# A change to a kernel

A Trainium2 kernel in Tile for eight cores. Each change is traced through the code before it is run; then its result is given, and at the end why.

## The inputs

From the reference program:

~~~python
kernel_name = 'mk_seq_preln_d1_jaxref_r8_f33dcc'
~~~

The reference program's inputs, by name, type and shape, before any split over the cores:

~~~text
L0_attn_X: bfloat16 [1, 2048, 256]
L0_attn_ln_g: bfloat16 [256]
L0_attn_ln_b: bfloat16 [256]
L0_attn_Wq: bfloat16 [256, 256]
L0_attn_bq: bfloat16 [256]
L0_attn_Wk: bfloat16 [256, 256]
L0_attn_bk: bfloat16 [256]
L0_attn_Wv: bfloat16 [256, 256]
L0_attn_bv: bfloat16 [256]
L0_attn_Wo: bfloat16 [256, 256]
L0_attn_bo: bfloat16 [256]
L0_ffn_SU_ug: bfloat16 [256]
L0_ffn_SU_dp: bfloat16 [1024]
L0_ffn_Wscale_ug: bfloat16 [2048]
L0_ffn_Wscale_dp: bfloat16 [256]
L0_ffn_W_up: bfloat16 [1024, 256]
L0_ffn_W_gate: bfloat16 [1024, 256]
L0_ffn_W_down: bfloat16 [256, 1024]
~~~

## The kernel

This version passes the check below.

~~~python
import itertools
import numpy as np
import ml_dtypes
import concourse.bass as bass
from concourse import mybir
dt = mybir.dt
AF = mybir.ActivationFunctionType
ALU = mybir.AluOpType
AX = mybir.AxisListType
BF, F32, I32 = dt.bfloat16, dt.float32, dt.int32
G = [list(range(8))]
NEG = -1.0e9
EPS = 1e-5
MARGIN = 280.0
KEYS = 64
PACE = 220
LMAX = 1e30
def _had(n):
    h = np.array([[1.0]], np.float32)
    while h.shape[0] < n:
        h = np.block([[h, h], [h, -h]])
    return h
def _blk(a):
    return a.reshape(2, 128, 256).transpose(1, 0, 2).reshape(128, 512)
_CW = {}
NC0 = 128 * 3 + 2
def _consts():
    p = np.arange(128)
    tri = np.where(p[:, None] > p[None, :], NEG, 0.0)
    hm = np.zeros((128, 2), np.float32)
    for h in range(2):
        for o in (0, 64):
            hm[o + 16 * h:o + 16 * h + 16, h] = 1.0
            hm[o + 32 + h, h] = 1.0
    half = np.concatenate([np.eye(128)[:, 64 * (r % 2):64 * (r % 2) + 64] for r in range(8)], 1)
    parts = [
        ("ident", np.eye(128)),
        ("tri", tri),
        ("maskq", np.concatenate([tri.T[:, 0:64]] * 2, 1)),
        ("hm", hm),
        ("maskf", tri.T),
        ("H", _blk(_had(256) / 16.0)),
        ("Hp", _had(128)),
        ("Hn", -_had(128)),
        ("half", half),
    ]
    off = 0
    for n, a in parts:
        _CW[n] = (off, off + a.shape[1])
        off += a.shape[1]
    return np.concatenate([a for _, a in parts], 1).astype(np.float32).astype(ml_dtypes.bfloat16)
def input_shard_spec():
    ax = ("core_a", "core_b", "hbm")
    return {
        "L0_attn_Wq": (None, ax),
        "L0_attn_Wk": (None, ax),
        "L0_attn_Wv": (None, ax),
        "L0_attn_bq": (ax,),
        "L0_attn_bk": (ax,),
        "L0_attn_bv": (ax,),
        "L0_ffn_W_up": (ax, None),
        "L0_ffn_W_gate": (ax, None),
        "L0_ffn_W_down": (ax, None),
        "L0_ffn_Wscale_dp": (ax,),
    }
def kernel(tc, ins, outs):
    nc = tc.nc
    V, A, T, P, SY = nc.vector, nc.scalar, nc.tensor, nc.gpsimd, nc.sync
    I = {k.split("_", 1)[1]: v for k, v in ins.items()}
    out = outs[0]
    cdram = nc.inline_tensor(_consts(), name="consts")
    ncw = cdram.shape[1] - 512
    eng = mybir.EngineType
    with (
        tc.tile_pool(name="sb", bufs=1) as sb,
        tc.tile_pool(name="wk", bufs=2) as wk,
        tc.tile_pool(name="pp", bufs=5) as pp,
        tc.tile_pool(name="psS", bufs=2, space=bass.MemoryType.PSUM) as psS,
        tc.tile_pool(name="psA", bufs=1, space=bass.MemoryType.PSUM) as psA,
        tc.tile_pool(name="psM", bufs=3, space=bass.MemoryType.PSUM) as psM,
    ):
        def m(shape, d, name):
            return psM.tile(shape, d, name=name, tag="m")
        def cc(n, a=None, b=None):
            o, e = _CW[n]
            return cst[:, o + (a or 0): (e if b is None else o + b)]
        def gather(dst, src):
            with tc.collective(replica_groups=G, shared_outs=[dst], sems=1) as cl:
                (r,) = cl.sems
                inc = cl.remote_dma_broadcast_einops(dst, src, remote_sem=r, repeat="R p f -> S p R f")
                cl.wait_inc(r, inc, acquire=[dst])
        xs = sb.tile([128, 2, 256], BF, name="xs")
        xr = I["attn_X"][0].rearrange("(c r j) d -> r c j d", c=4, r=8)
        cst = sb.tile([128, ncw], BF, name="cst")
        gb = sb.tile([128, 2, 2], BF, name="gb")
        wraw = sb.tile([128, 3, 2, 32], BF, name="wraw")
        braw = sb.tile([1, 3, 32], BF, name="braw")
        with tc.manual_schedule(engines={eng.SP, eng.Activation}):
            pid = SY.partition_id()
            for t in range(2):
                SY.dma_start(xs[:, t, :], xr[bass.ds(pid, 1), 2 * t:2 * t + 2].rearrange("r c j d -> (r c) j d"))
            A.dma_start(cst[:, 0:NC0], cdram[:, 0:NC0])
            A.dma_start(gb[:, 0, :], I["attn_ln_g"].rearrange("(k p) -> p k", p=128))
            A.dma_start(gb[:, 1, :], I["attn_ln_b"].rearrange("(k p) -> p k", p=128))
            for i, n in ((1, "k"), (0, "q")):
                A.dma_start(wraw[:, i], I[f"attn_W{n}"].rearrange("(k p) c -> p k c", p=128))
            wsu = sb.tile([128, 2, 1], BF, name="wsu")
            wn = sb.tile([128, 2, 256], BF, name="wn")
            wsd = sb.tile([32, 1], BF, name="wsd")
            wd = sb.tile([32, 1024], BF, name="wd")
            su = sb.tile([128, 2], BF, name="su")
            sd = sb.tile([128, 8], BF, name="sd")
            x4 = sb.tile([64, 2, 256], BF, name="x4")
            bob = sb.tile([128, 256], BF, name="bob")
            wo = sb.tile([128, 2, 256], BF, name="wo")
            wqk = sb.tile([128, 2, 128], BF, name="wqk")
            brow = sb.tile([1, 128], BF, name="brow")
            hs = sb.tile([128, 64], BF, name="hs")
            SY.dma_start(wsu[:], I["ffn_Wscale_ug"].rearrange("(g r p) -> p g r", g=2, r=8)[:, :, bass.ds(pid, 1)])
            SY.dma_start(wn[:, 0, :], I["ffn_W_up"][:, :])
            SY.dma_start(wn[:, 1, :], I["ffn_W_gate"][:, :])
            SY.dma_start(wsd[:], I["ffn_Wscale_dp"].rearrange("(p o) -> p o", o=1))
            SY.dma_start(wd[:], I["ffn_W_down"][:, :])
            for i, n in ((1, "k"), (0, "q"), (2, "v")):
                SY.dma_start(braw[:, i, :], I[f"attn_b{n}"].rearrange("(o c) -> o c", o=1))
            SY.dma_start(cst[:, NC0:ncw], cdram[:, NC0:ncw])
            SY.dma_start(wraw[:, 2], I["attn_Wv"].rearrange("(k p) c -> p k c", p=128))
            SY.dma_start(su[:], I["ffn_SU_ug"].rearrange("(k p) -> p k", p=128))
            SY.dma_start(sd[:], I["ffn_SU_dp"].rearrange("(k p) -> p k", p=128))
            SY.dma_start(bob[:], I["attn_bo"].rearrange("(o d) -> o d", o=1).to_broadcast([128, 256]))
            SY.dma_start(x4[:].unsqueeze(1), xr[bass.ds(pid, 1), 2:4].rearrange("r c j d -> j r c d"))
            SY.dma_start(hs[:].unsqueeze(1), cdram[:, ncw:ncw + 512].rearrange("p (r n) -> p r n", r=8)[:, bass.ds(pid, 1), :])
            SY.dma_start(wo[:], I["attn_Wo"].rearrange("(k p) d -> p k d", p=128))
        warm = sb.tile([128, 512], BF, name="warm")
        onesr = sb.tile([1, 128], BF, name="onesr")
        onec = sb.tile([128, 1], BF, name="onec")
        gbf = sb.tile([128, 2, 2], F32, name="gbf")
        bcol = sb.tile([128, 3], F32, name="bcol")
        hmf = sb.tile([128, 2], F32, name="hmf")
        bvb = sb.tile([128, 32], F32, name="bvb")
        nb = sb.tile([128, 2, 256], BF, name="nb")
        xnT = sb.tile([128, 2, 2, 2, 64], BF, name="xnT")
        xa = [sb.tile([128, 8, 2, 64], BF, name=f"xa{c}") for c in range(2)]
        xa23 = sb.tile([128, 8, 2, 2, 64], BF, name="xa23")
        mhalf = sb.tile([128, 1], F32, name="mhalf")
        qT = [sb.tile([128, 512], BF, name=f"qT{c}") for c in range(4)]
        kT = [sb.tile([128, 2, 512], BF, name=f"kT{c}") for c in range(4)]
        va = [sb.tile([128, 4, 2, 32], BF, name=f"va{c}") for c in range(4)]
        cm = [sb.tile([128, 4, 128], BF, name=f"cm{c}") for c in range(4)]
        kz = sb.tile([128, 2, KEYS], BF, name="kz")
        xb01 = sb.tile([128, 256], F32, name="xb01")
        xb = sb.tile([64, 2, 256], F32, name="xb")
        flg = sb.tile([128, 4, 8], F32, name="flg")
        ans = [sb.tile([128, 8, 32], BF, name=f"an{c}") for c in range(4)]
        rcv = [sb.tile([128, 8, 32], BF, name=f"rcv{c}") for c in range(4)]
        fl = sb.tile([128, 2], BF, name="fl")
        flall = sb.tile([128, 8, 2], BF, name="flall")
        wall = sb.tile([128, 8, 768], BF, name="wall")
        oall = {c: sb.tile([128 if c == 0 else 64, 8, 256], BF, name=f"oall{c}") for c in (0, 2)}
        oal = sb.tile([64, 8, 2, 128], BF, name="oal")
        def tok(c, k):
            return xa[c][:, :, k, :] if c < 2 else xa23[:, :, c - 2, k, :]
        def clear(c):
            P.memset(va[c][:], 0.0)
            P.memset(va[c][:, :, :, 16:17], 1.0)
            P.memset(cm[c][:], 0.0)
        mvs = [sb.tile([128, 2], F32, name=f"mv{t}") for t in range(2)]
        rss = [sb.tile([128, 1], F32, name=f"rs{t}") for t in range(2)]
        def stats(t):
            st = wk.tile([128, 6], F32, name="st")
            V.bn_stats(st[:], xs[:, t, :])
            V.bn_aggr(mvs[t][:], st[:])
            ve = wk.tile([128, 1], F32, name="ve")
            V.tensor_scalar(ve[:], mvs[t][:, 1:2], 1.0 + EPS, EPS * EPS, ALU.mult, ALU.add)
            P.tensor_tensor(rss[t][:], ve[:], mhalf[:], ALU.pow)
        def own(t):
            V.tensor_scalar(nb[:, t, :], xs[:, t, :], mvs[t][:, 0:1], rss[t][:], ALU.subtract, ALU.mult)
            if t == 0:
                V.tensor_copy(gbf[:], gb[:])
            pt = m([128, 2, 2, 64], BF, "pt")
            for k in range(2):
                T.transpose(pt[:, k].rearrange("p c n -> p (c n)"), nb[:, t, 128 * k:128 * k + 128], cc("ident"))
            for k in range(2):
                V.tensor_scalar(xnT[:, t, :, k, :], pt[:, k], gbf[:, 0, k:k + 1], gbf[:, 1, k:k + 1], ALU.mult, ALU.add)
            if t == 0:
                with tc.collective(replica_groups=G, shared_outs=[xa[0][:], xa[1][:]], sems=2) as cl:
                    for c in range(2):
                        inc = cl.remote_dma_broadcast_einops(
                            xa[c][:].rearrange("p R k n -> p R (k n)"), xnT[:, 0, c].rearrange("p k n -> p (k n)"),
                            remote_sem=cl.sems[c], repeat="R p f -> S p R f")
                    for c in range(2):
                        cl.wait_inc(cl.sems[c], inc, acquire=[xa[c][:]])
            else:
                gather(xa23[:].rearrange("p R c k n -> p R (c k n)"), xnT[:, 1].rearrange("p c k n -> p (c k n)"))
        def biases():
            pb_ = m([128, 33], F32, "pbias")
            T.matmul(pb_[:, 0:1], lhsT=brow[:], rhs=onesr[:, 0:1], start=True, stop=True)
            T.matmul(pb_[:, 1:33], lhsT=onesr[:], rhs=braw[:, 2, :], start=True, stop=True)
            V.tensor_copy(bcol[:, 0:1], pb_[:, 0:1])
            V.tensor_scalar(bcol[:, 1:3], hmf[:], pb_[:, 0:1], None, ALU.mult)
            V.tensor_copy(bvb[:], pb_[:, 1:33])
        def proj(c):
            p = m([128, 512], F32, "pj")
            for k in range(2):
                T.matmul(p[:], lhsT=wqk[:, k, :], rhs=tok(c, k), start=k == 0, stop=k == 1)
            return p
        def evac_kz(p):
            for h in range(2):
                A.activation(kz[0:64, h], p[64:128, 0:KEYS], AF.Identity, bias=bcol[64:128, 1 + h:2 + h], scale=hmf[64:128, h:h + 1])
        def evac_k(c, p, e=None):
            for h in range(2):
                if e is A:
                    A.activation(kT[c][0:64, h], p[64:128], AF.Identity, bias=bcol[64:128, 1 + h:2 + h], scale=hmf[64:128, h:h + 1])
                else:
                    V.tensor_scalar(kT[c][0:64, h], p[64:128], hmf[64:128, h:h + 1], bcol[64:128, 1 + h:2 + h], ALU.mult, ALU.add)
        def evac_q(c, p):
            V.tensor_scalar(qT[c][:], p[:], bcol[:, 0:1], None, ALU.add)
        def proj_max(c):
            mx = wk.tile([128, 4, 2], F32, name="mx")
            pm = m([128, 4, 2, KEYS], F32, "pm")
            for j in range(4):
                first = c == 0 and j == 0
                T.matmul(pm[:, j], lhsT=qT[c][:, 128 * j:128 * j + 128], rhs=kz[:], start=True, stop=not first)
                if first:
                    T.matmul(pm[:, j].rearrange("p h n -> p (h n)"), lhsT=cc("ident"), rhs=cc("maskq"), start=False, stop=True)
            V.tensor_reduce(mx[:], pm[:], axis=AX.X, op=ALU.max)
            set_shift(c, mx)
        def set_shift(c, mx):
            V.tensor_scalar(cm[c][:, :, 32:34], mx[:], -1.0, -MARGIN, ALU.mult, ALU.add)
        def proj_shift(c, split=False):
            if split:
                ps = psS.tile([128, 4, 128], F32, name="ps0", tag="S")
            else:
                ps = m([128, 4, 128], F32, "ps")
            for j in range(4):
                T.matmul(ps[:, j, :], lhsT=cm[c][:, j, :], rhs=cc("ident"), start=True, stop=True)
            pf = ps[32:64].rearrange("p j n -> p (j n)")
            if split:
                V.tensor_copy(qT[c][32:64, 0:256], pf[:, 0:256])
                A.copy(qT[c][32:64, 256:512], pf[:, 256:512])
            else:
                V.tensor_copy(qT[c][32:64], pf)
        def project(c):
            for k in range(2):
                yield 262, 0
                if k == 0:
                    p = m([128, 512], F32, "pj")
                T.matmul(p[:], lhsT=wqk[:, k, :], rhs=tok(c, k), start=k == 0, stop=k == 1)
            evac_q(c, p)
            yield 270, 1
            proj_max(c)
            yield 270, 2
            proj_shift(c)
            evac_k(c, p)
            yield from values(c)
        def values(c):
            for j in range(4):
                if j % 2 == 0:
                    yield 210, 0
                if j == 0:
                    pv = m([128, 4, 32], F32, "pv")
                for e in range(2):
                    po = pv[64 * e:64 * e + 64, j, :]
                    for k in range(2):
                        T.matmul(po, lhsT=tok(c, k)[:, 2 * j + e, :],
                                 rhs=wraw[:, 2, k, :], start=k == 0, stop=k == 1)
            V.tensor_tensor(va[c][:, :, :, 0:16], pv[:].rearrange("p j (h r) -> p j h r", h=2),
                            bvb[:].rearrange("p (h r) -> p h r", h=2).unsqueeze(1).to_broadcast([128, 4, 2, 16]), ALU.add)
        accs, Ss, prs, done = {}, {}, {}, {}
        def span(c, kb):
            return max(0, 128 * (kb - 4 * c))
        def scores(c, kb):
            kc, kj, q0, diag = kb // 4, kb % 4, span(c, kb), kb == 15
            S = Ss[c, kb] = psS.tile([128, 2, 512], F32, name="S", tag="S")
            for h in range(2):
                T.matmul(S[:, h, q0:512], lhsT=kT[kc][:, h, 128 * kj:128 * kj + 128], rhs=qT[c][:, q0:512],
                         start=True, stop=not diag)
                if diag:
                    T.matmul(S[:, h, q0:q0 + 128], lhsT=cc("ident"), rhs=cc("tri"), start=False, stop=True)
        def exps(c, kb):
            q0 = span(c, kb)
            pr = prs[c, kb] = pp.tile([128, 2, 512], BF, name="pr")
            A.activation(pr[:, :, q0:512], Ss.pop((c, kb))[:, :, q0:512], AF.Exp, scale=0.25)
            if 4 * c <= kb < 15:
                P.affine_select(out=pr[:, :, q0:q0 + 128], in_=pr[:, :, q0:q0 + 128], pattern=[[0, 2], [1, 128]],
                                compare_op=ALU.is_ge, fill=zero, base=0, channel_multiplier=-1)
        def av(c, kb):
            kc, kj = kb // 4, kb % 4
            if kb == 0:
                accs[c] = psA.tile([128, 4, 2, 17], F32, name="acc", tag="acc")
                T.matmul(accs[c][:].rearrange("p j h r -> p (j h r)"), lhsT=warm[:, 0:128], rhs=warm[:, 0:136], start=True, stop=True)
            pr = prs.pop((c, kb))
            for j in range(max(0, kb - 4 * c), 4):
                for h in range(2):
                    T.matmul(accs[c][:, j, h, :], lhsT=pr[:, h, 128 * j:128 * j + 128], rhs=va[kc][:, kj, h, 0:17],
                             start=False, stop=True, skip_group_check=True)
            done[c] = done.get(c, 0) + 1
            if done[c] == 4 * c + 4:
                rl = wk.tile([128, 4, 2], F32, name="rl")
                V.reciprocal(rl[:], accs[c][:, :, :, 16])
                for e in range(2):
                    V.tensor_tensor(ans[c][:].rearrange("p (j e) (h r) -> p j e h r", e=2, h=2)[:, :, e], accs[c][:, :, :, 0:16],
                                    rl[:].unsqueeze(3).to_broadcast([128, 4, 2, 16]), ALU.mult)
                V.tensor_scalar(flg[:, c].rearrange("p (s h) -> p s h", h=2), accs[c][:, :, :, 16], LMAX, None, ALU.is_le)
                send(c)
        def send(c):
            with tc.collective(replica_groups=G, shared_outs=[rcv[c][:]], sems=1) as cl:
                (r,) = cl.sems
                inc = cl.remote_dma_broadcast_einops(rcv[c][:], ans[c][:], remote_sem=r, rearrange="R p S f -> S p R f")
                cl.wait_inc(r, inc, acquire=[rcv[c][:]])
        def own_flags():
            V.tensor_reduce(fl[:, 0:1], flg[:].rearrange("p c s -> p (c s)"), axis=AX.X, op=ALU.min)
            V.tensor_copy(fl[:, 1:2], fl[:, 0:1])
        wsuf = sb.tile([128, 2, 1], F32, name="wsuf")
        suf = sb.tile([128, 2], F32, name="suf")
        wdf = sb.tile([32, 1], F32, name="wdf")
        wsc = sb.tile([128, 2, 256], BF, name="wsc")
        wds = sb.tile([32, 1024], BF, name="wds")
        wT = sb.tile([128, 2, 256], BF, name="wT")
        wdt = sb.tile([128, 8, 32], BF, name="wdt")
        mine = sb.tile([128, 768], BF, name="mine")
        def prep_scale():
            A.copy(wsuf[:], wsu[:])
            for g in range(2):
                A.activation(wsc[:, g, :], wn[:, g, :], AF.Copy, scale=wsuf[:, g, :])
            A.mul(wdf[:], wsd[:], 1.0 / 32)
            A.activation(wds[:], wd[:], AF.Copy, scale=wdf[:])
        def prep_up():
            pw = m([128, 2, 2, 128], BF, "pw")
            for k in range(2):
                for g in range(2):
                    T.transpose(pw[:, k, g, :], wsc[:, g, 128 * k:128 * k + 128], cc("ident"))
            V.tensor_copy(wT[:], pw[:].rearrange("p k g n -> p k (g n)"))
        def prep_down():
            pd = m([128, 8, 32], BF, "pd")
            for j in range(8):
                T.transpose(pd[:, j, :], wds[:, 128 * j:128 * j + 128], cc("ident")[0:32, 0:32])
            V.tensor_copy(wdt[:], pd[:])
        def prep_hup():
            ph1 = m([128, 2, 256], F32, "ph1")
            for k in range(2):
                for j in range(2):
                    T.matmul(ph1[:, k, :], lhsT=cc("H", 256 * j + 128 * k, 256 * j + 128 * k + 128), rhs=wT[:, j, :],
                             start=j == 0, stop=j == 1)
            for k in range(2):
                V.tensor_scalar(mine[:, 256 * k:256 * k + 256], ph1[:, k, :], suf[:, k:k + 1], None, ALU.mult)
        def hdown():
            for lo in range(0, 8, 2):
                yield 300, 0
                if lo == 0:
                    ph = m([128, 8, 32], F32, "ph")
                prep_hdown(ph, lo, lo + 2)
        def prep_hdown(ph, lo, hi):
            h8 = _had(8)
            for i in range(lo, hi):
                for j in range(8):
                    T.matmul(ph[:, i, :], lhsT=cc("Hp" if h8[i, j] > 0 else "Hn"), rhs=wdt[:, j, :],
                             start=j == 0, stop=j == 7)
            if hi == 8:
                V.tensor_tensor(mine[:, 512:768].rearrange("p (i o) -> p i o", i=8), ph[:],
                                sd[:].unsqueeze(2).to_broadcast([128, 8, 32]), ALU.mult)
        def gate_up(dst, c0, lo, hi, u):
            for i in range(lo, hi):
                for k in range(2):
                    T.matmul(dst[:, i - lo, :], lhsT=wall[:, i, 256 * k + c0:256 * k + c0 + 128], rhs=u[:, k, :],
                             start=k == 0, stop=k == 1)
        def down(po, zs, lo, hi):
            for i in range(lo, hi):
                T.matmul(po[:], lhsT=zs[:, i - lo, :], rhs=wall[:, :, 512 + 32 * i:544 + 32 * i], start=i == 0, stop=i == 7)
        def tail(cs, last):
            nt, c = 64 * len(cs), cs[0]
            hot = heat if last else (lambda n: None)
            res = xb01[:] if c == 0 else xb[:, c - 2, :]
            yield 70 * len(cs), 0
            pa = m([128, 2, nt], F32, "pa")
            for k in range(2):
                for e, ce in enumerate(cs):
                    T.matmul(pa[:, k, 64 * e:64 * e + 64], lhsT=rcv[ce][:, 4 * k:4 * k + 4, :].rearrange("p r f -> p (r f)"),
                             rhs=hs[:], start=True, stop=True)
            aT = wk.tile([128, 2, nt], BF, name="aT")
            V.tensor_copy(aT[:], pa[:])
            yield 262, 1
            px = m([nt, 256], F32, "px")
            for k in range(2):
                T.matmul(px[:], lhsT=aT[:, k, :], rhs=wo[:, k, :], start=k == 0, stop=k == 1)
            x2 = wk.tile([nt, 256], F32, name="x2")
            V.tensor_tensor(x2[:], px[:], res, ALU.add)
            st = wk.tile([nt, 6], F32, name="st2")
            V.bn_stats(st[:], x2[:])
            mv = wk.tile([nt, 2], F32, name="mv2")
            V.bn_aggr(mv[:], st[:])
            rs = wk.tile([nt, 1], F32, name="rs2")
            ve = wk.tile([nt, 1], F32, name="ve2")
            V.tensor_scalar(ve[:], mv[:, 1:2], EPS, None, ALU.add)
            yield 0, 2
            P.tensor_tensor(rs[:], ve[:], mhalf[0:nt, :], ALU.pow)
            if last:
                gather(flall[:], fl[:])
            yield 0, 1
            n = wk.tile([nt, 256], BF, name="n")
            V.tensor_scalar(n[:], x2[:], mv[:, 0:1], rs[:], ALU.subtract, ALU.mult)
            yield 70 * len(cs), 1
            hot(6)
            pn = m([128, 2, nt], BF, "pn")
            for k in range(2):
                T.transpose(pn[:, k, :], n[:, 128 * k:128 * k + 128], cc("ident")[0:nt, 0:nt])
            u = wk.tile([128, 2, nt], BF, name="u")
            V.tensor_copy(u[:], pn[:])
            if last:
                pgs = [psS.tile([128, 4, 64], F32, name=f"pgl{f}", tag="S") for f in range(2)]
                pus = [m([128, 4, 64], F32, f"pul{f}") for f in range(2)]
                sil = [wk.tile([128, 4, 64], BF, name=f"sil{f}") for f in range(2)]
                z = [wk.tile([128, 4, 64], BF, name=f"zl{f}") for f in range(2)]
                yield 0, 0
                for f in range(2):
                    gate_up(pgs[f], 128, 4 * f, 4 * f + 4, u)
                    A.activation(sil[f][:], pgs[f][:], AF.Silu)
                for f in range(2):
                    gate_up(pus[f], 0, 4 * f, 4 * f + 4, u)
                yield 0, 0
                for f in range(2):
                    V.tensor_tensor(z[f][:], sil[f][:], pus[f][:], ALU.mult)
                osl = [wk.tile([64, 128], BF, name=f"osl{f}") for f in range(2)]
                pol = [psS.tile([64, 128], F32, name=f"pol{f}", tag="S") for f in range(2)]
                for f in range(2):
                    for i in range(8):
                        T.matmul(pol[f][:], lhsT=z[i // 4][:, i % 4, :], rhs=wall[:, 4 * f:4 * f + 4, 512 + 32 * i:544 + 32 * i],
                                 start=i == 0, stop=i == 7)
                    V.tensor_tensor(osl[f][:], pol[f][:], x2[:, 128 * f:128 * f + 128], ALU.add)
                with tc.collective(replica_groups=G, shared_outs=[oal[:]], sems=2) as cl:
                    for f in range(2):
                        inc = cl.remote_dma_broadcast_einops(oal[:, :, f, :], osl[f][:], remote_sem=cl.sems[f], repeat="R p f -> S p R f")
                    for f in range(2):
                        cl.wait_inc(cl.sems[f], inc, acquire=[oal[:, :, f, :]])
                return
            z = wk.tile([128, 8, nt], BF, name="z")
            R = len(cs)
            w = 8 // R
            for r in range(R):
                i0 = w * r
                yield 270, 1 - r
                pg = m([128, w, nt], F32, "pg")
                gate_up(pg[:, 0:w // 2], 128, i0, i0 + w // 2, u)
                yield 270, 0
                gate_up(pg[:, w // 2:w], 128, i0 + w // 2, i0 + w, u)
                yield 270, 1
                th = wk.tile([128, w, nt], F32, name="th")
                A.activation(th[:], pg[:], AF.Tanh, scale=0.5)
                pup = m([128, w, nt], F32, "pup")
                gate_up(pup[:, 0:w // 2], 0, i0, i0 + w // 2, u)
                yield 270, 0
                z1 = wk.tile([128, w, nt], F32, name="z1")
                V.scalar_tensor_tensor(z1[:], th[:], 1.0, pg[:], ALU.add, ALU.mult)
                gate_up(pup[:, w // 2:w], 0, i0 + w // 2, i0 + w, u)
                yield 0, 1
                V.scalar_tensor_tensor(z[:, i0:i0 + w, :], z1[:], 0.5, pup[:], ALU.mult, ALU.mult)
            for i in range(0, 8, 2):
                yield 262, int(i == 0)
                if i == 0:
                    po = m([nt, 256], F32, "po")
                down(po, z[:, i:i + 2], i, i + 2)
            os_ = wk.tile([nt, 256], BF, name="os")
            V.tensor_tensor(os_[:], po[:], x2[:], ALU.add)
            yield 0, 1
            if c == 3:
                gather(oal[:].rearrange("p r f d -> p r (f d)"), os_[:])
                return
            gather(oall[c][:], os_[:])
            for e, ce in enumerate(cs):
                SY.dma_start(out[0, 512 * ce:512 * ce + 512].rearrange("(r j) d -> j r d", r=8), oall[c][64 * e:64 * e + 64])
        def fallback():
            for c in range(4):
                evac_q(c, proj(c))
                part = wk.tile([128, 4, 2, 4], F32, name="part")
                V.memset(part[:], NEG)
                for j in range(4):
                    for b in range(c + 1):
                        w = 512 if b < c else 128 * (j + 1)
                        for h in range(2):
                            pm = m([128, 512], F32, "pmf")
                            T.matmul(pm[:, 0:w], lhsT=qT[c][:, 128 * j:128 * j + 128], rhs=kT[b][:, h, 0:w],
                                     start=True, stop=b < c)
                            if b == c:
                                T.matmul(pm[:, w - 128:w], lhsT=cc("ident"), rhs=cc("maskf"), start=False, stop=True)
                            V.tensor_reduce(part[:, j, h, b:b + 1], pm[:, 0:w], axis=AX.X, op=ALU.max)
                mx = wk.tile([128, 4, 2], F32, name="mx")
                V.tensor_reduce(mx[:], part[:], axis=AX.X, op=ALU.max)
                set_shift(c, mx)
                proj_shift(c)
            for c in range(4):
                done[c] = 0
                for kb in range(4 * c + 4):
                    scores(c, kb)
                    exps(c, kb)
                    av(c, kb)
                if c:
                    run(tail([0, 1] if c == 1 else [c], False))
        def run(*gs):
            for _ in itertools.chain(*gs):
                pass
        def heat(n):
            w = psA.tile([128, 512], F32, name="heat", tag="acc")
            for _ in range(n):
                T.matmul(w[:], lhsT=warm[:, 0:128], rhs=warm[:], start=True, stop=True)
        zero = P.to_reg(0.0)
        with tc.manual_schedule(engines={eng.PE, eng.Activation, eng.DVE, eng.Pool}):
            V.memset(warm[:], 0.0)
            V.memset(wqk[:], 0.0)
            V.memset(brow[:], 0.0)
            V.memset(brow[:, 96:98], 1.0)
            V.memset(kz[:], 0.0)
            for c in range(2):
                V.memset(kT[c][64:128], 0.0)
            P.memset(mhalf[:], -0.5)
            P.memset(onesr[:], 1.0)
            P.memset(onec[:], 1.0)
            clear(0)
            for c in range(2, 4):
                P.memset(kT[c][64:128], 0.0)
            heat(12)
            stats(0)
            stats(1)
            for i in (1, 0):
                A.copy(wqk[:, :, 64 * i:64 * i + 32], wraw[:, i])
            prep_scale()
            own(0)
            heat(2)
            V.tensor_copy(hmf[:], cc("hm"))
            own(1)
            prep_up()
            for i in (1, 0):
                V.tensor_copy(brow[:, 64 * i:64 * i + 32], braw[:, i, :])
            biases()
            P.tensor_copy(suf[:], su[:])
            clear(1)
            prep_down()
            p0 = proj(0)
            evac_q(0, p0)
            evac_kz(p0)
            proj_max(0)
            evac_k(0, p0, A)
            p1 = proj(1)
            evac_q(1, p1)
            heat(2)
            proj_shift(0, True)
            scores(0, 0)
            run(values(0))
            clear(2)
            clear(3)
            P.tensor_tensor(xb01[:], xs[:, 0, :], bob[:], ALU.add)
            P.tensor_tensor(xb[:], x4[:], bob[0:64].unsqueeze(1).to_broadcast([64, 2, 256]), ALU.add)
            steps = [(c, kb) for c in range(4) for kb in range(4 * c + 4)]
            def unit(f, cost, *a):
                yield cost, 0
                f(*a)
            chains = [
                [0, 0, unit(proj_max, 270, 1)],
                [1, 2, unit(proj_shift, 270, 1)],
                [2, 2, unit(evac_k, 0, 1, p1)],
                [2, 5, values(1)],
                [4, 11, project(2)],
                [4, 12, hdown()],
                [6, 13, unit(prep_hup, 530)],
                [13, 13, unit(gather, 0, wall[:], mine[:])],
                [13, 22, project(3)],
                [16, 33, tail([0, 1], False)],
                [26, 40, tail([2], False)],
            ]
            nxt = {id(g): next(g[2]) for g in chains}
            late = []
            room = 0
            for n, (c, kb) in enumerate(steps):
                if n + 1 < len(steps):
                    scores(*steps[n + 1])
                exps(c, kb)
                for q in [q for q in late if n - q >= (2 if steps[q][1] >= 4 * steps[q][0] or steps[q][1] == 0 else 1)]:
                    av(*steps[q])
                    late.remove(q)
                late.append(n)
                room = min(room, 0) + 0.35 * (512 - span(c, kb)) + PACE
                for g in chains:
                    while nxt[id(g)] is not None and n >= g[0]:
                        cost, gap = nxt[id(g)]
                        if gap:
                            g[0] = max(g[0], n + gap) if g[0] <= n else g[0]
                            nxt[id(g)] = (cost, 0)
                            continue
                        if cost and room < cost / 2 and n < g[1]:
                            break
                        room -= cost
                        nxt[id(g)] = next(g[2], None)
            for q in late:
                av(*steps[q])
            own_flags()
            run(*[g[2] for g in chains])
            t3 = tail([3], True)
            next(t3)
            next(t3)
            next(t3)
            next(t3)
            next(t3)
            next(t3)
            next(t3)
            f1 = wk.tile([128, 1], BF, name="f1")
            V.tensor_reduce(f1[:], flall[:, :, 0], axis=AX.X, op=ALU.min)
            pfl = psA.tile([1, 1], F32, name="pfl", tag="acc")
            T.matmul(pfl[:], lhsT=f1[:], rhs=onec[:], start=True, stop=True)
            fi = wk.tile([1, 1], I32, name="fi")
            V.tensor_scalar(fi[:], pfl[:], 127.5, None, ALU.is_lt)
            run(t3)
        bad = nc.values_load(fi[0:1, 0:1], min_val=0, max_val=1)
        with tc.If(bad > 0):
            fallback()
        SY.dma_start(out[0, 1536:2048].rearrange("(r j) d -> j r d", r=8), oal[:].rearrange("p r f d -> p r (f d)"))
~~~

## The check

Each version is built for the chip and then run in the instruction-level simulator with its race detector on. The run must end, and the outputs must be finite and agree with the reference within bounds. A version can fail by a data race, a semaphore race, a deadlock, NaN or inf, wrong values, a read of memory that it has not written, or a refusal by the build. The simulator fills memory that was never written with NaN and refuses most reads of bytes that still belong to an earlier tile. Tile gives a tile its slot at its first write; tiles of one tag take their slots in the order in which the code first writes them, while other ready work may be reordered; a deadlock over slots is found when the kernel is built.

## Change 1, to the kernel above

~~~diff
--- before.py
+++ after.py
@@ -204,42 +204,59 @@
             for k in range(2):
                 T.matmul(p[:], lhsT=wqk[:, k, :], rhs=tok(c, k), start=k == 0, stop=k == 1)
             return p
-        def evac_kz(p):
+        def evac_k(c, p):
             for h in range(2):
-                A.activation(kz[0:64, h], p[64:128, 0:KEYS], AF.Identity, bias=bcol[64:128, 1 + h:2 + h], scale=hmf[64:128, h:h + 1])
-        def evac_k(c, p, e=None):
-            for h in range(2):
-                if e is A:
-                    A.activation(kT[c][0:64, h], p[64:128], AF.Identity, bias=bcol[64:128, 1 + h:2 + h], scale=hmf[64:128, h:h + 1])
-                else:
-                    V.tensor_scalar(kT[c][0:64, h], p[64:128], hmf[64:128, h:h + 1], bcol[64:128, 1 + h:2 + h], ALU.mult, ALU.add)
+                V.tensor_scalar(kT[c][0:64, h], p[64:128], hmf[64:128, h:h + 1], bcol[64:128, 1 + h:2 + h], ALU.mult, ALU.add)
         def evac_q(c, p):
             V.tensor_scalar(qT[c][:], p[:], bcol[:, 0:1], None, ALU.add)
         def proj_max(c):
             mx = wk.tile([128, 4, 2], F32, name="mx")
             pm = m([128, 4, 2, KEYS], F32, "pm")
             for j in range(4):
-                first = c == 0 and j == 0
-                T.matmul(pm[:, j], lhsT=qT[c][:, 128 * j:128 * j + 128], rhs=kz[:], start=True, stop=not first)
-                if first:
-                    T.matmul(pm[:, j].rearrange("p h n -> p (h n)"), lhsT=cc("ident"), rhs=cc("maskq"), start=False, stop=True)
+                T.matmul(pm[:, j], lhsT=qT[c][:, 128 * j:128 * j + 128], rhs=kz[:], start=True, stop=True)
             V.tensor_reduce(mx[:], pm[:], axis=AX.X, op=ALU.max)
             set_shift(c, mx)
         def set_shift(c, mx):
             V.tensor_scalar(cm[c][:, :, 32:34], mx[:], -1.0, -MARGIN, ALU.mult, ALU.add)
-        def proj_shift(c, split=False):
-            if split:
-                ps = psS.tile([128, 4, 128], F32, name="ps0", tag="S")
-            else:
-                ps = m([128, 4, 128], F32, "ps")
+        def first_chunk():
+            half = [slice(0, 256), slice(256, 512)]
+            p = [m([128, 256], F32, f"p0{e}") for e in range(2)]
+            for e in range(2):
+                for k in range(2):
+                    T.matmul(p[e][:], lhsT=wqk[:, k, :], rhs=xa[0][:, 4 * e:4 * e + 4, k, :], start=k == 0, stop=k == 1)
+            for h in range(2):
+                V.tensor_scalar(kz[0:64, h], p[0][64:128, 0:KEYS], hmf[64:128, h:h + 1], bcol[64:128, 1 + h:2 + h], ALU.mult, ALU.add)
+            V.tensor_scalar(qT[0][:, half[0]], p[0][:], bcol[:, 0:1], None, ALU.add)
+            A.activation(qT[0][:, half[1]], p[1][:], AF.Identity, bias=bcol[:, 0:1])
+            heat(2)
+            pm = psS.tile([128, 2, 2, 256], F32, name="pm0", tag="S")
+            mx = wk.tile([128, 4, 2], F32, name="mx")
+            for j in range(4):
+                o = pm[:, j // 2, 0, 128 * (j % 2):128 * (j % 2) + 128]
+                T.matmul(o, lhsT=qT[0][:, 128 * j:128 * j + 128], rhs=kz[:].rearrange("p h n -> p (h n)"), start=True, stop=j > 0)
+                if j == 0:
+                    T.matmul(o, lhsT=cc("ident"), rhs=cc("maskq"), start=False, stop=True)
+            p1 = proj(1)
+            for e in range(2):
+                V.tensor_reduce(mx[:, 2 * e:2 * e + 2], pm[:, e, 0].rearrange("p (j h n) -> p j h n", j=2, h=2), axis=AX.X, op=ALU.max)
+                V.tensor_scalar(cm[0][:, 2 * e:2 * e + 2, 32:34], mx[:, 2 * e:2 * e + 2], -1.0, -MARGIN, ALU.mult, ALU.add)
+                for h in range(2):
+                    A.activation(kT[0][0:64, h, half[e]], p[e][64:128], AF.Identity, bias=bcol[64:128, 1 + h:2 + h], scale=hmf[64:128, h:h + 1])
+            ps = psS.tile([128, 2, 512], F32, name="ps0", tag="S")
+            for j in range(4):
+                T.matmul(ps[:, j // 2, 128 * (j % 2):128 * (j % 2) + 128], lhsT=cm[0][:, j, :], rhs=cc("ident"), start=True, stop=True)
+            V.tensor_copy(qT[0][32:64, half[0]], ps[32:64, 0, 0:256])
+            A.copy(qT[0][32:64, half[1]], ps[32:64, 1, 0:256])
+            heat(1)
+            evac_q(1, p1)
+            return p1
+        def proj_shift(c):
+            ps = m([128, 4, 128], F32, "ps")
             for j in range(4):
                 T.matmul(ps[:, j, :], lhsT=cm[c][:, j, :], rhs=cc("ident"), start=True, stop=True)
             pf = ps[32:64].rearrange("p j n -> p (j n)")
-            if split:
-                V.tensor_copy(qT[c][32:64, 0:256], pf[:, 0:256])
-                A.copy(qT[c][32:64, 256:512], pf[:, 256:512])
-            else:
-                V.tensor_copy(qT[c][32:64], pf)
+            V.tensor_copy(qT[c][32:64], pf)
+            shifted.add(c)
         def project(c):
             for k in range(2):
                 yield 262, 0
@@ -247,11 +264,12 @@
                     p = m([128, 512], F32, "pj")
                 T.matmul(p[:], lhsT=wqk[:, k, :], rhs=tok(c, k), start=k == 0, stop=k == 1)
             evac_q(c, p)
-            yield 270, 1
+            yield 270, 2
             proj_max(c)
             yield 270, 2
             proj_shift(c)
             evac_k(c, p)
+            keyed.add(c)
             yield from values(c)
         def values(c):
             for j in range(4):
@@ -267,10 +285,12 @@
             V.tensor_tensor(va[c][:, :, :, 0:16], pv[:].rearrange("p j (h r) -> p j h r", h=2),
                             bvb[:].rearrange("p (h r) -> p h r", h=2).unsqueeze(1).to_broadcast([128, 4, 2, 16]), ALU.add)
         accs, Ss, prs, done = {}, {}, {}, {}
+        shifted, keyed = {0}, {0, 1}
         def span(c, kb):
             return max(0, 128 * (kb - 4 * c))
         def scores(c, kb):
             kc, kj, q0, diag = kb // 4, kb % 4, span(c, kb), kb == 15
+            assert c in shifted and kc in keyed
             S = Ss[c, kb] = psS.tile([128, 2, 512], F32, name="S", tag="S")
             for h in range(2):
                 T.matmul(S[:, h, q0:512], lhsT=kT[kc][:, h, 128 * kj:128 * kj + 128], rhs=qT[c][:, q0:512],
@@ -528,21 +548,14 @@
             V.tensor_copy(hmf[:], cc("hm"))
             own(1)
             prep_up()
+            heat(3)
             for i in (1, 0):
                 V.tensor_copy(brow[:, 64 * i:64 * i + 32], braw[:, i, :])
             biases()
             P.tensor_copy(suf[:], su[:])
             clear(1)
             prep_down()
-            p0 = proj(0)
-            evac_q(0, p0)
-            evac_kz(p0)
-            proj_max(0)
-            evac_k(0, p0, A)
-            p1 = proj(1)
-            evac_q(1, p1)
-            heat(2)
-            proj_shift(0, True)
+            p1 = first_chunk()
             scores(0, 0)
             run(values(0))
             clear(2)
@@ -558,13 +571,13 @@
                 [1, 2, unit(proj_shift, 270, 1)],
                 [2, 2, unit(evac_k, 0, 1, p1)],
                 [2, 5, values(1)],
-                [4, 11, project(2)],
-                [4, 12, hdown()],
-                [6, 13, unit(prep_hup, 530)],
+                [4, 9, project(2)],
+                [3, 9, hdown()],
+                [9, 13, unit(prep_hup, 530)],
                 [13, 13, unit(gather, 0, wall[:], mine[:])],
                 [13, 22, project(3)],
-                [16, 33, tail([0, 1], False)],
                 [26, 40, tail([2], False)],
+                [16, 40, tail([0, 1], False)],
             ]
             nxt = {id(g): next(g[2]) for g in chains}
             late = []
~~~

### Trace

1. The hunks in order.
 - The projection helpers: `evac_kz` goes, `evac_k` becomes VectorE only, `proj_max` loses its mask case, and `first_chunk` is new (two `m` tiles `p00`, `p01`; two `S` tiles `pm0`, `ps0`; `kz`, `qT[0]`, `cm[0]`, `kT[0]`, `heat` on `acc`).
 - `proj_shift` loses `split` and records `shifted`.
 - `project`: the first gap goes from 1 to 2; it records `keyed`.
 - `scores`: `assert c in shifted and kc in keyed`.
 - Startup: `heat(3)` is added, and `first_chunk()` replaces the chunk-0 sequence.
 - Chains: new windows for `project(2)`, `hdown`, `prep_hup`; `tail([2])` now precedes `tail([0, 1])`, whose deadline is 40.

2. Names. `first_chunk` uses `heat`, `proj`, `evac_q`; all are defined before the call in the scheduled block. `shifted` and `keyed` are bound before any call. `unit(evac_k, 0, 1, p1)` gives `evac_k(1, p1)`, which fits the new signature. `fallback` calls `evac_q`, `proj`, `set_shift` and `proj_shift(c)`, none with a removed argument.

3. `first_chunk` shapes. The rhs `xa[0][:, 4 * e:4 * e + 4, k, :]` is 4×64 = 256 columns into `p[e]`, 1 KiB of one bank. `kz[0:64, h]` takes keys 0..63 from `p[0]`, which holds columns 0..255. The VectorE operands `p[0][64:128]`, `hmf[64:128]`, `bcol[64:128]` match `evac_k`'s form: one PSUM tensor plus pointer scalars. `pm0` is 2×2×256 fp32 = 4 KiB, two banks; j = 0,1 lie at columns 0 and 128 of the first, j = 2,3 of the second. `kz` flattened is 128 columns, as is `maskq`. The reduce view 2×2×64 gives `mx[:, 2e:2e+2]`, [128,2,2].

4. Does a `start=True` in `pm0` spoil the masked group? j = 0 runs start, then the mask matmul with `start=False` onto set bits, and only then j = 1 clears the bank's bits. By the Trainium skill's PSUM page bits are cleared but not data, and j = 0 needs no further accumulation. The sum stands.

5. Unwritten bytes? `kz` is zeroed whole before its rows 0..63 are written; `kT[0][64:128]` is zeroed at startup, and its rows 0..63 are filled for both halves by the `e` and `h` loops. `qT[0]` halves cover 0..511; rows 32..63 are then replaced by `ps` rows 32..63, both halves. `cm[0]` columns 32:34 are written for j pairs 0..1 and 2..3 before the `ps0` matmuls. The unused half of each `pm0` and `ps0` bank is never read.

6. Slots at startup. `m` has three: `pd` is copied out before; then `p00`, `p01`, `p1` are live together, exactly three. No fourth `m` tile appears inside `first_chunk`, because `pm0` and `ps0` use `S`. Next comes `pv` of `values(0)`: `p00` and `p01` have their last reads (the ACT writes of `kT[0]`) already issued, and these depend on nothing later. `S` has two: `pm0`, `ps0`, then `S(0,0)` reuses `pm0` after its reduces. `acc` only carries `heat` tiles until `av(0,0)`. TensorE runs `proj(1)` before the `ps0` matmuls; it needs only `xa[1]`, so there is no cycle.

7. Banks: VectorE reads `ps` bank 0 and ScalarE bank 1; `p[0]` is read by both engines, which Tile's same-bank tracking serializes within the tensor.

8. Can the assertion fire? `scores(2, 0)` is step 12, issued at n = 11, and `project(2)` has two gaps of 2; were it to start at its deadline 9, the shift would come at 13. So the room must be run. n=0: 399.2−270. n=1: 354.4−270, `proj_shift(1)`. n=2: 309.6, `evac_k`, values 210, leaving 99.6. n=3: 264.8−210 = 54.8; `hdown` needs 150 and stays. n=4: 399.2−262 = 137.2 ≥ 131, so the second half also runs: −124.8; gap to 6. n=5: 274.4, `hdown` 300: −25.6. n=6: 373.6−270 = 103.6, `proj_max(2)`; gap to 8. n=7: 399.2, `hdown`: 99.2. n=8: 399.2−270, `proj_shift(2)`, `evac_k`, `keyed`. That is three steps before n = 11. `scores(1,0)` is issued at n=3 after the shift at n=1.

9. Later: n=8 also starts values; n=9: 273.6−210, then `hdown` is forced for its last two parts: −536.4. n=12: 399.2 ≥ 265, `prep_hup`. n=13: `gather`, with `mine` complete (columns 512.. at n=9, 0..511 at n=12). `project(3)` starts n=13 and 14, max at 16, shift at 18; `scores(3,0)` is issued at n=23. `scores` with kc=2 begins at step 20 and kc=3 at step 36, both after their keys. `m` tiles in n=4..9: `pj`, `ph` and one of `pm`/`ps`/`pv`; at most three.

10. Do the interleaved tails exhaust `m`? `tail([0, 1])` starts n=16, after `send(1)` at n=13. `tail([2])` starts n=26, after `send(2)` at n=25. At n=26 `pa` joins a live `pup` of tail 01, whose `pg` was last read at n=25; tail 01 then reads `pup` and takes a new `pg`. n=27: `px`, read at once. n=28: `pup`. n=31: `pn` then `po` of tail 01. n=32: `pg` of tail 2; n=34: `pup`. Live: `po`, `pg`, `pup`, three. Tail 01 keeps `po` because 129.2 < 131 at n=32..35, but it needs no new tile. n=35 and 36 finish `pg` and `pup`; n=37 takes `po` of tail 2. Two remain.

11. Do `wk` slots hold? Tail 01 and tail 2 each hold one `x2`, `z`, `os`: two slots. `u` of tail 01 is last used at n=29; tail 2's comes at n=31. Tail 3's `x2` comes after `run(*[g[2] for g in chains])`, which finishes both. That run issues tail 2's gather, then tail 01's, in the same order on all cores, to distinct destinations `oall[2]` and `oall[0]`.

12. Weighing. The riskiest new access is `scores(2, 0)` under the tight `project(2)` gaps; `room < cost / 2` with 137.2 against 131 at n=4 lets it finish at n=8. The three-slot `m` peak at n=34 also fits. No fault was found; the forecast is a pass, with the remaining doubt in builder checks that the lines do not show.

Verdict before the run: it passes the check (chance of passing: 86 in 100).

### Result

The version passed the check.

## Why change 1 passed

A near version produced NaN or inf:

~~~text
concourse.bass_interp.WorkerFailure: Worker process crashed during simulation: 1 (exit code 1), 2 (exit code 1), 3 (exit code 1), 4 (exit code 1), 5 (exit code 1), 6 (exit code 1), 7 (exit code 1), 8 (exit code 1)
Worker 1 raised bass_rust.NonfiniteError: dt.float32@S_642_set:[[1024, 128], [1, 1024]]_acted has 2 nonfinite elements, 0.00152587890625%
(The other workers' errors are in this exception's `raised`, and on stderr.)
~~~

From that version to this one:

~~~diff
--- before.py
+++ after.py
@@ -257,4 +257,5 @@
             pf = ps[32:64].rearrange("p j n -> p (j n)")
             V.tensor_copy(qT[c][32:64], pf)
+            shifted.add(c)
         def project(c):
             for k in range(2):
@@ -269,4 +270,5 @@
             proj_shift(c)
             evac_k(c, p)
+            keyed.add(c)
             yield from values(c)
         def values(c):
@@ -284,8 +286,10 @@
                             bvb[:].rearrange("p (h r) -> p h r", h=2).unsqueeze(1).to_broadcast([128, 4, 2, 16]), ALU.add)
         accs, Ss, prs, done = {}, {}, {}, {}
+        shifted, keyed = {0}, {0, 1}
         def span(c, kb):
             return max(0, 128 * (kb - 4 * c))
         def scores(c, kb):
             kc, kj, q0, diag = kb // 4, kb % 4, span(c, kb), kb == 15
+            assert c in shifted and kc in keyed
             S = Ss[c, kb] = psS.tile([128, 2, 512], F32, name="S", tag="S")
             for h in range(2):
@@ -568,6 +572,6 @@
                 [2, 2, unit(evac_k, 0, 1, p1)],
                 [2, 5, values(1)],
-                [3, 8, hdown()],
-                [5, 11, project(2)],
+                [4, 9, project(2)],
+                [3, 9, hdown()],
                 [9, 13, unit(prep_hup, 530)],
                 [13, 13, unit(gather, 0, wall[:], mine[:])],
~~~

The place where it could break is `scores(2, 0)`. It is issued at n=11 and reads `qT[2]` rows 32..63, which hold the shift only once `proj_shift(2)` has been emitted. Tile orders accesses by the order in which the code emits them, so a late shift is no race; the matmul reads the earlier bytes. `[4, 9, project(2)]`, placed ahead of `[3, 9, hdown()]`, keeps it right: both projection halves go at n=4, the max at 6 and the shift at 8.

In the near version `[3, 8, hdown()]` comes first. It takes 300 at each of n=4..7, leaving 99.2, below the 131 that `project(2)` needs. Both halves then run at n=8, the max at 10 and the shift at 12. `scores` for (2, 0) and for (2, 1), the latter issued at the head of n=12, precede it.

`evac_q` leaves those rows zero, since `wqk` and `brow` are zero there, so the scores go unshifted into `AF.Exp`. Two nonfinite elements out of 131072 on an `S` tile fit isolated exp overflow, not unwritten keys. The message does not name the chunk, but S(2,0) and S(2,1) are the only score tiles whose inputs differ from those of the version that passed. `assert c in shifted and kc in keyed` with `shifted.add(c)` would stop such an order while the program is emitted; that combination is not run. The rule comes from the code.

On a chip. No chip run of this version is shown, and a pass in the simulator leaves that open.

The trace in hindsight. The forecast was right. Step 8 decided it: it ran the room by hand and put `proj_shift(2)` at n=8, before `scores(2, 0)` at n=11; the recount agrees, 137.2 against 131 included. Steps 9 to 11 also recount correctly: `prep_hup` at n=12, the shift of chunk 3 at n=18 against n=23, at most three live `m` tiles at n=34, and both tails left for the closing run. The pass settles the doubt left in step 12 about builder checks. The trace took the assertion as the danger without saying what a late shift would do: unshifted scores overflowing in the exp.

To carry over. When chains emitted under a work budget are reordered or their windows moved, run the budget by hand and check that each producer is emitted before the step whose matmul reads its bytes; the tracker cannot flag a read that the code emits too early.
